# A change to a kernel

A Trainium2 kernel in raw Bass. Each change is traced through the code before it is run; then its result is given, and at the end why.

## The inputs

From the reference program:

~~~python
kernel_name = 'mk_conv_preact_d1_conv_nhwc512_r2_c3d0ce'
_drawn_inputs = setup_inputs
def setup_inputs(seed: int=0):
    np.random.seed(seed)
    _w = jnp.asarray
    def _rec_inputs():
        import jax
        import jax.numpy as jnp
        _gk = jax.random.key(seed)
        x = -0.0003957 + 1 * jax.random.normal(jax.random.fold_in(_gk, 1), (8, 56, 56, 256), jnp.float32)
        return x
    x = _rec_inputs()
    def _L0_conv_setup():
        import jax, jax.numpy as jnp
        import numpy as np
        DIM = 256
        HEADS = 8
        HEAD_DIM = DIM // HEADS
        N_WIN = 7
        TOPK = 4
        SCALE = DIM ** (-0.5)
        def _grid2seq(t, rs):
            B, C, H, W = t.shape
            rh, rw = (H // rs[0], W // rs[1])
            t = t.reshape(B, HEADS, HEAD_DIM, rh, rs[0], rw, rs[1])
            t = t.transpose(0, 1, 3, 5, 4, 6, 2)
            return (t.reshape(B, HEADS, rh * rw, rs[0] * rs[1], HEAD_DIM), rh, rw)
        def _seq2grid(t, rh, rw, rs):
            B, m, nreg, _, d = t.shape
            t = t.reshape(B, m, rh, rw, rs[0], rs[1], d)
            t = t.transpose(0, 1, 6, 2, 4, 3, 5)
            return t.reshape(B, m * d, rh * rs[0], rw * rs[1])
        key = jax.random.key(seed)
        ks = jax.random.split(key, 7)
        B, H, W = (8, 56, 56)
        x = jax.random.normal(ks[0], (B, H, W, DIM), dtype=jnp.float32)
        qkv_w = jax.random.normal(ks[1], (3 * DIM, DIM), dtype=jnp.float32) * DIM ** (-0.5)
        qkv_b = jnp.zeros((3 * DIM,), dtype=jnp.float32)
        lepe_w = jax.random.normal(ks[2], (DIM, 1, 3, 3), dtype=jnp.float32) * 0.1
        lepe_b = jnp.zeros((DIM,), dtype=jnp.float32)
        out_w = jax.random.normal(ks[3], (DIM, DIM), dtype=jnp.float32) * DIM ** (-0.5)
        out_b = jnp.zeros((DIM,), dtype=jnp.float32)
        return {'x': x, 'qkv_w': qkv_w, 'qkv_b': qkv_b, 'lepe_w': lepe_w, 'lepe_b': lepe_b, 'out_w': out_w, 'out_b': out_b}
    _L0_conv_all = _L0_conv_setup()
    _L0_conv_in = {k: v for k, v in _L0_conv_all.items() if k in ('qkv_w', 'qkv_b', 'lepe_w', 'lepe_b', 'out_w', 'out_b')}
    del _L0_conv_all
    return {'x': x, 'L0_conv_qkv_w': _L0_conv_in['qkv_w'], 'L0_conv_qkv_b': _L0_conv_in['qkv_b'], 'L0_conv_lepe_w': _L0_conv_in['lepe_w'], 'L0_conv_lepe_b': _L0_conv_in['lepe_b'], 'L0_conv_out_w': _L0_conv_in['out_w'], 'L0_conv_out_b': _L0_conv_in['out_b']}
def setup_inputs(seed=0):
    import zlib
    import numpy as np
    out = dict(_drawn_inputs(seed))
    spreads = {'L0_conv_qkv_b': (0.0, 0.1), 'L0_conv_lepe_b': (0.0, 0.1), 'L0_conv_out_b': (0.0, 0.1)}
    factors = {}
    for name, (base, spread) in spreads.items():
        noise = np.random.default_rng([zlib.crc32(name.encode()), seed]).standard_normal(out[name].shape)
        drawn = base * np.exp(spread * noise) if base else spread * noise
        out[name] = jnp.asarray(drawn.astype(out[name].dtype))
    for name, factor in factors.items():
        out[name] = (out[name] * factor).astype(out[name].dtype)
    return out
~~~

## The kernel

This version passes the check below. Parts that the changes do not touch are left out, as marked.

~~~python
from contextlib import ExitStack
import concourse.bass as bass
from concourse import mybir
F32 = mybir.dt.float32
U32 = mybir.dt.uint32
ALU = mybir.AluOpType
ACT = mybir.ActivationFunctionType
AX = mybir.AxisListType
P = 128
NB, H, W, C = 8, 56, 56, 256
HEADS, HD = 8, 32
NWIN, TOPK = 7, 4
RS = H // NWIN
RT = RS * RS
NREG = NWIN * NWIN
ROW = RS * W
TOK = H * W
KC = C // P
HG = P // HD
KEYS = TOPK * RT
CH = KEYS // P
PADW = W + 2
TWO = PADW + W
GROUP = C // 32
EPS = 1e-5
SCALE = C ** -0.5
TAPS = 9
MID_TAP = 4
OUTER_TAPS = [t for t in range(TAPS) if t != MID_TAP]
LAST = NWIN - 1
GROUPS = {0: NWIN}
# ... lines 32 to 64 stand in the diff
        def sem(name):
            return ctx.enter_context(nc.semaphore(name))
        wqkv = sb("wqkv", [P, KC, 3 * C])
        wout = sb("wout", [P, KC, C])
# ... lines 69 to 71 left out
        taps = sb("taps", [P, KC, TAPS])
        btap = sb("btap", [P, KC])
        ident = sb("ident", [P, P])
# ... lines 75 to 84 stand in the diff
        k_sel = sb("k_sel", [P, K_SLOTS, KC, KEYS])
        v_sel = sb("v_sel", [P, V_SLOTS, CH, C])
        o_norm = sb("o_norm", [P, 2, P])
        recips = sb("recips", [P, HG, HD])
        recips_t = sb("recips_t", [P, P])
        neg_max = sb("neg_max", [P, 2, HG])
# ... lines 91 to 96 left out
        var2 = sb("var2", [P, KC])
        rstd = sb("rstd", [P, KC])
        neg_half = sb("neg_half", [P, KC])
        shift = sb("shift", [P, KC])
# ... lines 101 to 107 left out
        idx_row = sb("idx_row", [1, 2, TOPK * NREG], U32)
        s_bank = ctx.enter_context(nc.psum_tensor("s_bank", [P, HG, 512], F32))
        pt_bank = ctx.enter_context(nc.psum_tensor("pt_bank", [P, 512], F32))
        o_bank = ctx.enter_context(nc.psum_tensor("o_bank", [P, 512], F32))
        chunk_bank = [ctx.enter_context(nc.psum_tensor(f"chunk_bank{i}", [P, 512], F32)) for i in range(2)]
        early_bank = [chunk_bank[0][:, :], chunk_bank[1][:, :], s_bank[:, 0, :], s_bank[:, 1, :], s_bank[:, 2, :],
# ... lines 114 to 120 stand in the diff
        chunk_full = [sem(f"chunk_full{i}") for i in range(EARLY_BANKS)]
# ... lines 122 to 128 stand in the diff
        mean_done, var_done, rstd_ready, scale_ready = map(
            sem, ("mean_done", "var_done", "rstd_ready", "scale_ready"))
        sums_ready, means_evac, top_done = map(sem, ("sums_ready", "means_evac", "top_done"))
        halo_done, mid_done, lepe_step, lepe_rows = map(sem, ("halo_done", "mid_done", "lepe_step", "lepe_rows"))
        k_sel_done = sem("k_sel_done")
        scores_done, max_done, exp_done, inv_done, o_normed = map(
            sem, ("scores_done", "max_done", "exp_done", "inv_done", "o_normed"))
        recips_done, recips_turned, recips_evac = map(sem, ("recips_done", "recips_turned", "recips_evac"))
        probs_turned, probs_t_evac, attn_done, o_row_done = map(
# ... lines 138 to 140 left out
        def bank_of(kind, n, k):
            return early_bank[place[kind, n, k][0]]
        def wait_bank(eng, kind, n, k):
            i, before = place[kind, n, k]
            if before:
                eng.wait_ge(chunk_free[i], before)
        def wait_full(eng, kind, n, k):
            i, before = place[kind, n, k]
            eng.wait_ge(chunk_full[i], before + 1)
# ... lines 150 to 154 left out
        def free(kind, n, k):
            return chunk_free[place[kind, n, k][0]]
        def wait_x(eng, n):
            eng.wait_ge(x_loaded[n % X_RING], 16 * (n // X_RING + 1))
        def by_region(flat):
            return flat.rearrange("p (g r c) -> p r g c", g=NWIN, r=RS)
        def by_image(flat):
# ... lines 162 to 171 stand in the diff
            words = nc.values_load_multi_w_load_instructions(
                idx_row[0:1, (r // NREG) % 2, first:first + n * TOPK], engines=[engine], min_val=0, max_val=NREG - 1,
# ... lines 174 to 177 left out
        def _(sp):
            def store_values(n):
                b, rr = divmod(n, NWIN)
                for m in range(2):
                    wait_taken(sp, "vt", n, m)
                if b >= 2 and rr == 0:
# ... lines 184 to 195 stand in the diff
                for j in range(TOPK):
                    half = RT * (j % 2)
                    sp.dma_start(v_sel[half:half + RT, r % V_SLOTS, j // 2, :],
                                 kept[:, bass.ds(reg[j] * RS, RS), :]).then_inc(v_sel_in[r % V_SLOTS], 16)
            def load_index(b):
                sp.wait_ge(top_done, b + 1)
                if b >= 2:
                    sp.wait_ge(k_sel_done, NREG * (b - 1))
                sp.dma_start(idx_row[:, b % 2, :], top_idx[:, 0:TOPK]).then_inc(idx_in, 16)
            sp.dma_start(ident[:], ident_d).then_inc(ident_in, 16)
            sp.dma_start(group[:], group_d).then_inc(weights_in, 16)
            sp.dma_start(bqkv[:], b_qkv).then_inc(weights_in, 16)
            sp.dma_start(taps[:], w_tap).then_inc(weights_in, 16)
            sp.dma_start(btap[:], b_tap).then_inc(weights_in, 16)
# ... lines 210 to 232 stand in the diff
        def _(pool):
            key_regions = {}
            def gather_keys(r):
                b = r // NREG
                if r % NREG == 0:
                    pool.wait_ge(idx_in, 16 * (b + 1))
# ... lines 239 to 265 left out
            def halo(n):
# ... lines 267 to 272 left out
                if rr:
                    last = pool.tensor_copy(v_band[:, above, :, RS + 1, 1:1 + W], v_band[:, here, :, 1, 1:1 + W])
                else:
                    last = pool.memset(v_band[:, above, :, RS + 1, 1:1 + W], 0.0)
                if rr < LAST:
                    last = pool.tensor_copy(v_band[:, below, :, 0, 1:1 + W], v_band[:, here, :, RS, 1:1 + W])
                else:
                    last = pool.memset(v_band[:, below, :, 0, 1:1 + W], 0.0)
                    if n == ROWS - 1:
                        last = pool.memset(v_band[:, here, :, RS + 1, 1:1 + W], 0.0)
# ... lines 283 to 292 stand in the diff
                pool.dma_start(resid[:, g % 2, :, :], x[g]).then_inc(resid_in[g % 2], 16)
            def store_row(g):
                wait_taken(pool, "out", g, 0)
                wait_taken(pool, "out", g, 1)
                pool.dma_start(out[g], resid[:, g % 2, :, :]).then_inc(out_stored[g % 2], 16)
            for n in range(X_RING):
                load_x(n)
            pool.memset(neg_half[:], -0.5).then_inc(zeros_done, 1)
            pool.memset(v_band[:, :, :, :, 0:PADW:PADW - 1].rearrange("p b k r c -> p (b k r) c"), 0.0)
# ... lines 302 to 329 stand in the diff
                if not is_row(n):
                    return
                b, rr = divmod(n, NWIN)
                if b >= 2 and rr == 0:
                    act.wait_ge(k_sel_done, NREG * (b - 1))
# ... lines 335 to 338 left out
            def v_out(n, k):
                if not is_row(n):
                    return
                if n >= BANDS and k == 0:
                    act.wait_ge(lepe_rows, n - BANDS + 1)
                wait_full(act, "v", n, k)
                act.activation(v_band[:, n % BANDS, k, 1:1 + RS, 1:1 + W], in_image(bank_of("v", n, k)[:, 0:ROW]),
                               ACT.Identity, bias=bqkv[:, 2 * KC + k:2 * KC + k + 1]).then_inc(free("v", n, k), 1)
# ... lines 347 to 364 stand in the diff
                act.wait_ge(qk_full, b + 1)
                for m in range(2 * KC):
                    ins = act.activation(qk_mean[:, m, :], side(NREG * m, NREG),
                                         ACT.Identity, bias=bqkv[:, m:m + 1], scale=1.0 / RT)
                ins.then_inc(qk_taken, 1)
            def exp(r, u):
# ... lines 371 to 377 left out
            def probs_t_out(r, hf):
                act.wait_ge(probs_turned, 2 * r + hf + 1)
                if r >= 2 and hf == 0:
                    act.wait_ge(attn_done, r - 1)
                act.copy(probs_t[:, r % 2, hf, :], pt_bank[:, :]).then_inc(probs_t_evac, 1)
# ... lines 383 to 405 stand in the diff
                    if is_region(r):
                        probs_t_out(r, 1)
# ... lines 408 to 425 stand in the diff
            def settle(ins):
                own[0] += 1
                ins.then_inc(dve_self, 1)
                dve.wait_ge(dve_self, own[0])
            def prepare():
                dve.wait_ge(weights_in, 16 * N_WEIGHTS)
                dve.tensor_scalar(bq_scaled[:], bqkv[:, 0:KC], SCALE, None, ALU.mult).then_inc(setup_done, 1)
            tap_count = [0]
            tap_at = {}
            def outer_tap(n, i):
# ... lines 436 to 461 left out
            def x_sums(n, k):
# ... lines 463 to 468 left out
                dve.tensor_reduce(x_sum[:, k, rr * NWIN:(rr + 1) * NWIN],
                                  xn[:, k, n % X_RING, :].rearrange("p (r g c) -> p g r c", r=RS, g=NWIN), AX.XY,
                                  ALU.add).then_inc(x_read, 1)
            def normalize(n, k):
                if not is_row(n):
                    return
                dve.wait_ge(scale_ready, n // NWIN + 1)
# ... lines 476 to 484 stand in the diff
            def mean_out(b):
                dve.wait_ge(mean_full, b + 1)
                if b:
                    dve.wait_ge(scale_ready, b)
                dve.tensor_copy(mean[:], side(0, KC)).then_inc(mean_taken, 1)
            def image_var(b):
                dve.wait_ge(mean_taken, b + 1)
                settle(dve.tensor_tensor(dev[:], mv[:, :, 0], mean[:], ALU.subtract))
                settle(dve.tensor_tensor(dev[:], dev[:], dev[:], ALU.mult))
                dve.tensor_tensor(var2[:], dev[:], mv[:, :, 1], ALU.add).then_inc(var_done, 1)
            def image_eps(b):
                dve.wait_ge(var_full, b + 1)
                dve.tensor_scalar(var2[:], side(KC, KC), EPS, None, ALU.add).then_inc(var_eps, 1)
            def image_scale(b):
                dve.wait_ge(rstd_ready, b + 1)
                settle(dve.scalar_tensor_tensor(shift[:], mean[:], -1.0, rstd[:], ALU.mult, ALU.mult))
                dve.tensor_scalar(shift_sum[:], shift[:], float(RT), None, ALU.mult).then_inc(scale_ready, 1)
            def image_sums(b):
                dve.wait_ge(scale_ready, b + 1)
                for k in range(KC):
                    ins = dve.tensor_scalar(xn_sum[:, k, :], x_sum[:, k, :], rstd[:, k:k + 1],
                                            shift_sum[:, k:k + 1], ALU.mult, ALU.add)
                ins.then_inc(sums_ready, 1)
            def affinity_out(b):
                dve.wait_ge(aff_full, b + 1)
                dve.tensor_copy(affinity, side(2 * KC * NREG, NREG)[0:NREG, :]).then_inc(aff_taken, 1)
            def choose(b):
                dve.wait_ge(aff_taken, b + 1)
                if b:
                    dve.wait_ge(idx_in, 16 * b)
                settle(dve.max(top[:], affinity))
                dve.max_index(top_idx[:], top[:], affinity).then_inc(top_done, 1)
# ... lines 517 to 525 left out
            def maximum(r, hf):
                dve.wait_ge(scores_done, r + 1)
                dve.tensor_reduce(neg_max[:, r % 2, 2 * hf:2 * hf + 2], s_bank[:, 2 * hf:2 * hf + 2, 0:KEYS],
                                  AX.X, ALU.max, negate=True).then_inc(max_done, 1)
# ... lines 530 to 532 left out
            def spread(r):
# ... lines 534 to 536 left out
                dve.tensor_copy(recips[:], rdenom[:, r % 2, :].unsqueeze(2).to_broadcast([P, HG, HD])
                                ).then_inc(recips_done, 1)
            def normalize_o(r):
                if r >= 2:
# ... lines 541 to 651 stand in the diff
                    return
                wait_taken(pe, "v", n, 0)
                wait_taken(pe, "v", n, 1)
                wait_bank(pe, "vt", n, m)
                for q in range(2):
                    at = (1 + 2 * (2 * m + q)) * PADW + 1
                    for k in range(KC):
                        two_rows = v_band[:, n % BANDS, k, :, :].rearrange("p r c -> p (r c)")[:, at:at + TWO]
                        last = pe.transpose(bank_of("vt", n, m)[0:TWO, C * q + P * k:C * q + P * (k + 1)],
                                            two_rows, ident[:])
                last.then_inc(full("vt", n, m), 1)
            def group_means(b):
                if b == 0:
                    pe.wait_ge(weights_in, 16 * N_WEIGHTS)
                pe.wait_ge(mean_done, b + 1)
                pe.matmul(side(0, KC), group[:], mv[:, :, 0], start=True, stop=True).then_inc(mean_full, 1)
            def group_vars(b):
                pe.wait_ge(var_done, b + 1)
                pe.matmul(side(KC, KC), group[:], var2[:], start=True, stop=True).then_inc(var_full, 1)
# ... lines 671 to 678 left out
            def affinities(b):
                pe.wait_ge(qk_taken, b + 1)
                for k in range(KC):
                    last = pe.matmul(side(2 * KC * NREG, NREG)[0:NREG, :], qk_mean[:, k, :], qk_mean[:, KC + k, :],
                                     start=(k == 0), stop=(k == KC - 1))
                last.then_inc(aff_full, 1)
            def scores(r):
                g, rc = divmod(r, NWIN)
                pe.wait_ge(k_sel_done, r + 1)
                if rc == 0:
                    wait_taken(pe, "q", g, 0)
# ... lines 690 to 707 stand in the diff
                        at = P * (CH * (u % 2) + c)
                        t = pe.transpose(pt_bank[:, at:at + P], probs[:, u, P * c:P * (c + 1)], ident[:])
                t.then_inc(probs_turned, 1)
            def attend(r):
# ... lines 712 to 716 left out
                for k in range(KC):
                    for c in range(CH):
                        for u in range(HG):
                            head = HG * k + u
                            at = P * (CH * (u % 2) + c) + RT * k
                            last = pe.matmul(o_bank[HD * u:HD * (u + 1), RT * k:RT * (k + 1)],
# ... lines 723 to 725 left out
                last.then_inc(attn_done, 1)
            def turn_recips(r):
                pe.wait_ge(recips_done, r + 1)
                if r:
# ... lines 730 to 755 stand in the diff
                        group_vars(xr // NWIN)
                    elif rc == 4 and last_row and is_row(xr):
                        pe.wait_ge(var_eps, xr // NWIN + 1)
                    if is_region(r + 1):
# ... lines 760 to 795 stand in the diff
    from concourse.bass_utils import run_bass_kernel_spmd as run
# ... lines 797 to 817 left out
~~~

## The check

Each version is built for the chip and then run in the instruction-level simulator with its race detector on. The run must end, and the outputs must be finite and agree with the reference within bounds. A version can fail by a data race, a semaphore race, a deadlock, NaN or inf, wrong values, a read of memory that it has not written, or a refusal by the build. The simulator fills memory that was never written with NaN and refuses most reads of bytes that still belong to an earlier tile.

## Change 1, to the kernel above

~~~diff
--- before.py
+++ after.py
@@ -32,33 +32,57 @@
 LAST_TAP = KC * (TAPS - 1) - KC
 V_SLOTS = 3
 K_SLOTS = 2
-RING = NWIN + 1
-X_RING = NWIN + 2
-LEPE_RING = NWIN + 3
-BANDS = 3
+Q_RING = 2
+X_RING = 2 * NWIN
+LEPE_RING = 4
+BANDS = NWIN + 1
 EARLY_BANKS = 6
 ALL = NB * NREG
 ROWS = NB * NWIN
-A_LEAD = NWIN
-X_LEAD = 2 * NWIN
-def rows_in_order():
-    return range(-X_LEAD - 1, ROWS + 2)
+KV_LEAD = NWIN
+Q_LEAD = 2
+TAP_LEAD = 1
+MID_LEAD = 2
+NORM_LEAD = NWIN + 1
+STAT_LEAD = 2 * NWIN
+LOAD_LEAD = 2 * NWIN + 1
+STEPS = ROWS + 1
+QUARTERS = 2 * KC
+HALF = ROW // 2
+def is_row(n):
+    return 0 <= n < ROWS
+def is_region(r):
+    return 0 <= r < ALL
+def early_order():
+    for n in range(NWIN):
+        yield "v", n
+        if n:
+            yield "vt", n - 1
+    yield "vt", LAST
+    yield "q", 0
+    for n in range(NWIN):
+        yield "k", n
+def step_order(s):
+    kv, out, vt, q = s + KV_LEAD, ("out", s - 1), ("vt", s + KV_LEAD), ("q", s + Q_LEAD)
+    if s % NWIN == LAST:
+        return [("v", kv), ("k", kv), vt, out, q]
+    return [("v", kv), ("k", kv), out, vt, q]
 def chunk_places():
     places = {}
     used = [0] * EARLY_BANKS
-    n = 0
-    for s in rows_in_order():
-        banks = EARLY_BANKS if s < -1 else 2
-        for key in [("v", s + A_LEAD, 0), ("out", s - 2, 1), ("v", s + A_LEAD, 1),
-                    ("k", s + A_LEAD, 1), ("k", s + A_LEAD, 0), ("out", s - 1, 0), ("vt", s + A_LEAD, 1),
-                    ("q", s + A_LEAD + 1, 0), ("vt", s + A_LEAD, 0), ("q", s + A_LEAD + 1, 1)]:
-            if 0 <= key[1] < ROWS:
-                places[key] = (n % banks, used[n % banks])
-                used[n % banks] += 1
-                n += 1
-    return places, used
+    def put(chunks, banks):
+        keys = [(kind, n, k) for kind, n in chunks if is_row(n) for k in range(2)]
+        for i, key in enumerate(keys):
+            places[key] = (i % banks, used[i % banks])
+            used[i % banks] += 1
+    put(early_order(), EARLY_BANKS)
+    early = list(used)
+    put([("q", 1)], 2)
+    for s in range(STEPS):
+        put(step_order(s), 2)
+    return places, early
 def attention_kernel(nc, x, w_qkv, w_out, b_qkv, b_out, w_tap, b_tap, ident_d, group_d, v_dram, out):
-    place, chunks_in = chunk_places()
+    place, early_chunks = chunk_places()
     with ExitStack() as ctx:
         def sb(name, shape, dt=F32):
             return ctx.enter_context(nc.sbuf_tensor(name, shape, dt))
@@ -75,10 +99,10 @@
         group = sb("group", [P, P])
         xn = sb("xn", [P, KC, X_RING, ROW])
         k_all = sb("k_all", [P, 2, KC, TOK])
-        q_all = sb("q_all", [P, RING, KC, NWIN, RT])
+        q_all = sb("q_all", [P, Q_RING, KC, NWIN, RT])
         lepe = sb("lepe", [P, KC, LEPE_RING, ROW])
         v_band = sb("v_band", [P, BANDS, KC, RS + 2, PADW])
-        v_stage = sb("v_stage", [TWO, 4, C])
+        v_stage = sb("v_stage", [TWO, 2, 4, C])
         resid = sb("resid", [P, 2, KC, ROW])
         probs = sb("probs", [P, HG, KEYS])
         probs_t = sb("probs_t", [P, 2, 2, 2 * CH * P])
@@ -114,7 +138,7 @@
                       pt_bank[:, :]]
         ident_in, weights_in, idx_in = map(sem, ("ident_in", "weights_in", "idx_in"))
         x_loaded = [sem(f"x_loaded{i}") for i in range(X_RING)]
-        v_stored = sem("v_stored")
+        v_stored = [sem(f"v_stored{i}") for i in range(2)]
         v_sel_in = [sem(f"v_sel_in{i}") for i in range(V_SLOTS)]
         resid_in = [sem(f"resid_in{i}") for i in range(2)]
         out_stored = [sem(f"out_stored{i}") for i in range(2)]
@@ -122,7 +146,7 @@
         chunk_free = [sem(f"chunk_free{i}") for i in range(EARLY_BANKS)]
         dve_self = sem("dve_self")
         setup_done, zeros_done, edges_clear = sem("setup_done"), sem("zeros_done"), sem("edges_clear")
-        x_read, row_normed = sem("x_read"), sem("row_normed")
+        x_read, early_normed, row_normed = sem("x_read"), sem("early_normed"), sem("row_normed")
         mean_full, var_full, qk_full, qk_taken, aff_full, aff_taken, mean_taken, var_eps = map(
             sem, ("mean_full", "var_full", "qk_full", "qk_taken", "aff_full", "aff_taken", "mean_taken",
                   "var_eps"))
@@ -162,10 +186,6 @@
             return flat.rearrange("p (r g c) -> p r g c", r=RS, g=NWIN)
         def in_image(flat):
             return flat.rearrange("p (r c) -> p r c", c=W)
-        def is_row(n):
-            return 0 <= n < ROWS
-        def is_region(r):
-            return 0 <= r < ALL
         N_WEIGHTS = 7
         def chosen(engine, r, n):
             first = TOPK * (r % NREG)
@@ -184,12 +204,19 @@
                     sp.wait_ge(attn_done, NREG * (b - 1))
                 for h in range(2):
                     sp.dma_start(v_dram[b % 2, h:RS:2, rr * W:(rr + 1) * W, :].rearrange("q t d -> t q d"),
-                                 v_stage[PADW * h:PADW * h + W, :, :]).then_inc(v_stored, 16)
+                                 v_stage[PADW * h:PADW * h + W, n % 2, :, :]).then_inc(v_stored[n % 2], 16)
             value_regions = {}
             def select_values(r):
+                b = r // NREG
+                if r % NREG == 0:
+                    sp.wait_ge(idx_in, 16 * (b + 1))
                 if r % NWIN in GROUPS:
                     value_regions.update(chosen(mybir.EngineType.SP, r, GROUPS[r % NWIN]))
                 reg = value_regions.pop(r)
+                if r % NREG == 0:
+                    n = b * NWIN + LAST
+                    sp.wait_ge(v_stored[0], 32 * (n // 2 + 1))
+                    sp.wait_ge(v_stored[1], 32 * ((n + 1) // 2))
                 if r >= V_SLOTS:
                     sp.wait_ge(attn_done, r - V_SLOTS + 1)
                 kept = v_dram[(r // NREG) % 2]
@@ -210,23 +237,24 @@
             sp.dma_start(wqkv[:], w_qkv.rearrange("(k p) o -> p k o", p=P)).then_inc(weights_in, 16)
             sp.dma_start(wout[:], w_out.rearrange("(k p) o -> p k o", p=P)).then_inc(weights_in, 16)
             sp.dma_start(bout[:], b_out).then_inc(weights_in, 16)
-            for s in rows_in_order():
-                rr = s % NWIN
+            for n in range(NWIN):
+                store_values(n)
+                if n == 3:
+                    load_index(0)
+            select_values(0)
+            select_values(1)
+            for s in range(STEPS):
+                rr, kv = s % NWIN, s + KV_LEAD
                 for rc in range(NWIN):
                     r = s * NWIN + rc
-                    if rc == 0 and is_row(s + A_LEAD - 1) and rr:
-                        store_values(s + A_LEAD - 1)
-                    if rc == 4 and rr == 0 and is_row(s + A_LEAD):
-                        load_index((s + A_LEAD) // NWIN)
-                    if is_region(r + 2) and (r + 2) % NREG >= 2:
+                    if rc == 5 and rr == LAST and is_row(kv):
+                        store_values(kv)
+                    if is_region(r + 2):
                         select_values(r + 2)
-                    if rc == 6 and rr == LAST and is_row(s + A_LEAD):
-                        n = s + A_LEAD
-                        store_values(n)
-                        sp.wait_ge(idx_in, 16 * (n // NWIN + 1))
-                        sp.wait_ge(v_stored, 32 * (n + 1))
-                        select_values(r + 1)
-                        select_values(r + 2)
+                    if rc == 4 and rr == 0 and is_row(kv):
+                        load_index(kv // NWIN)
+                    if rc == 6 and rr != LAST and is_row(kv):
+                        store_values(kv)
             for i in range(2):
                 sp.wait_ge(out_stored[i], 16 * (ROWS // 2))
         @block.gpsimd
@@ -283,10 +311,18 @@
                 last.then_inc(halo_done, 1)
             def load_x(n):
                 if n >= X_RING:
-                    for kind in ("v", "k"):
-                        for k in range(KC):
-                            wait_full(pool, kind, n - X_RING, k)
+                    for k in range(KC):
+                        wait_full(pool, "q", n - X_RING, k)
                 pool.dma_start(xn[:, :, n % X_RING, :], x[n]).then_inc(x_loaded[n % X_RING], 16)
+            def image_rstd(b):
+                pool.wait_ge(var_eps, b + 1)
+                pool.tensor_tensor(rstd[:], var2[:], neg_half[:], ALU.pow).then_inc(rstd_ready, 1)
+            def normalize(n, k):
+                pool.wait_ge(scale_ready, n // NWIN + 1)
+                pool.wait_ge(x_read, 2 * KC * (n + 1))
+                row = xn[:, k, n % X_RING, :]
+                pool.tensor_scalar(row, row, rstd[:, k:k + 1], shift[:, k:k + 1], ALU.mult, ALU.add
+                                   ).then_inc(row_normed, 1)
             def load_resid(g):
                 if g >= 2:
                     pool.wait_ge(out_stored[g % 2], 16 * (g // 2))
@@ -302,28 +338,45 @@
             pool.memset(v_band[:, 0, :, 0, 1:1 + W], 0.0).then_inc(edges_clear, 1)
             pool.wait_ge(zeros_done, 1)
             pool.wait_ge(edges_clear, 1)
-            for s in rows_in_order():
-                if s == -1:
-                    pool.wait_ge(weights_in, 16 * N_WEIGHTS)
+            image_rstd(0)
+            pool.wait_ge(weights_in, 16 * N_WEIGHTS)
+            for n in range(NWIN):
+                halo(n)
+                if n < MID_LEAD:
+                    mid_tap(n, 0)
+                    mid_tap(n, 1)
+            load_x(X_RING)
+            image_rstd(1)
+            gather_keys(0)
+            gather_keys(1)
+            for s in range(STEPS):
+                rr, kv, xr = s % NWIN, s + KV_LEAD, s + STAT_LEAD
                 for rc in range(NWIN):
                     r = s * NWIN + rc
                     if is_region(r + 2):
                         gather_keys(r + 2)
                     if is_region(r - 2):
                         take_region(r - 2)
-                    if rc == 3 and s % NWIN == LAST and is_row(s + X_LEAD):
-                        pool.wait_ge(var_eps, (s + X_LEAD) // NWIN + 1)
-                        pool.tensor_tensor(rstd[:], var2[:], neg_half[:], ALU.pow).then_inc(rstd_ready, 1)
-                    if rc == 0 and X_RING <= s + X_LEAD + 1 < ROWS:
-                        load_x(s + X_LEAD + 1)
-                    if rc == 4 and is_row(s - 2):
-                        store_row(s - 2)
-                    if rc == 5 and is_row(s):
-                        load_resid(s)
-                    if rc in (3, 4) and is_row(s + A_LEAD):
-                        mid_tap(s + A_LEAD, rc - 3)
-                    if rc == 6 and is_row(s + A_LEAD):
-                        halo(s + A_LEAD)
+                    if rc == 0 and is_row(s + LOAD_LEAD):
+                        load_x(s + LOAD_LEAD)
+                    elif rc == 1 and is_row(s + MID_LEAD):
+                        mid_tap(s + MID_LEAD, 0)
+                    elif rc == 2 and is_row(s + MID_LEAD):
+                        mid_tap(s + MID_LEAD, 1)
+                    elif rc == 3:
+                        if rr == LAST and is_row(xr):
+                            image_rstd(xr // NWIN)
+                        if is_row(kv):
+                            halo(kv)
+                    elif rc == 4 and is_row(s + NORM_LEAD):
+                        normalize(s + NORM_LEAD, 1)
+                    elif rc == 5:
+                        if is_row(s + NORM_LEAD):
+                            normalize(s + NORM_LEAD, 0)
+                        if is_row(s):
+                            load_resid(s)
+                    elif rc == 6 and is_row(s - 1):
+                        store_row(s - 1)
         @block.scalar
         def _(act):
             def k_out(n, k):
@@ -347,18 +400,19 @@
             def vt_out(n, m):
                 if not is_row(n):
                     return
-                if n:
-                    act.wait_ge(v_stored, 32 * n)
+                if n >= 2:
+                    act.wait_ge(v_stored[n % 2], 32 * (n // 2))
                 wait_full(act, "vt", n, m)
                 bank = bank_of("vt", n, m)
-                act.copy(v_stage[:, 2 * m:2 * m + 2, :].rearrange("p q c -> p (q c)"), bank[0:TWO, :]).then_inc(free("vt", n, m), 1)
+                act.copy(v_stage[:, n % 2, 2 * m:2 * m + 2, :].rearrange("p q c -> p (q c)"), bank[0:TWO, :]
+                         ).then_inc(free("vt", n, m), 1)
             def q_out(n, k):
                 if not is_row(n):
                     return
-                if n >= RING:
-                    act.wait_ge(scores_done, NWIN * (n - RING + 1))
+                if n >= Q_RING:
+                    act.wait_ge(scores_done, NWIN * (n - Q_RING + 1))
                 wait_full(act, "q", n, k)
-                act.activation(q_all[:, n % RING, k, :, :].rearrange("p g (r c) -> p r g c", r=RS),
+                act.activation(q_all[:, n % Q_RING, k, :, :].rearrange("p g (r c) -> p r g c", r=RS),
                                by_image(bank_of("q", n, k)[:, 0:ROW]), ACT.Identity,
                                bias=bq_scaled[:, k:k + 1], scale=SCALE).then_inc(free("q", n, k), 1)
             def qk_means_out(b):
@@ -383,23 +437,53 @@
             def recips_out(r):
                 act.wait_ge(recips_turned, r + 1)
                 act.copy(recips_t[:], o_bank[:, P:2 * P]).then_inc(recips_evac, 1)
-            for s in rows_in_order():
-                xr, ar = s + X_LEAD, s + A_LEAD
-                if ar == -1:
-                    act.wait_ge(weights_in, 16 * N_WEIGHTS)
-                    act.wait_ge(setup_done, 1)
+            act.wait_ge(weights_in, 16 * N_WEIGHTS)
+            act.wait_ge(setup_done, 1)
+            for n in range(NWIN):
+                v_out(n, 0)
+                v_out(n, 1)
+                if n:
+                    vt_out(n - 1, 0)
+                    vt_out(n - 1, 1)
+                if n == 1:
+                    qk_means_out(0)
+            vt_out(LAST, 0)
+            vt_out(LAST, 1)
+            q_out(0, 0)
+            q_out(0, 1)
+            for n in range(NWIN):
+                k_out(n, 0)
+                k_out(n, 1)
+            for u in range(HG):
+                exp(0, u)
+            q_out(1, 0)
+            q_out(1, 1)
+            for s in range(STEPS):
+                kv, first, last_row = s + KV_LEAD, s % NWIN == 0, s % NWIN == LAST
                 for rc in range(NWIN):
                     r = s * NWIN + rc
-                    if rc == 4:
-                        k_out(ar, 0)
                     if is_region(r):
                         probs_t_out(r, 0)
                     if rc == 0:
-                        q_out(ar, 1)
+                        if first and s:
+                            q_out(s - 1 + Q_LEAD, 0)
+                        if s:
+                            q_out(s - 1 + Q_LEAD, 1)
                     elif rc == 1:
-                        v_out(ar, 0)
-                    elif rc == 6:
-                        vt_out(ar, 0)
+                        v_out(kv, 0)
+                    elif rc == 2:
+                        v_out(kv, 1)
+                    elif rc == 3:
+                        k_out(kv, 0)
+                    elif rc == 4:
+                        k_out(kv, 1)
+                        if last_row:
+                            vt_out(kv, 0)
+                    elif rc == 5:
+                        vt_out(kv, 1 if last_row else 0)
+                    elif not last_row:
+                        vt_out(kv, 1)
+                        q_out(s + Q_LEAD, 0)
                     if is_region(r + 1):
                         exp(r + 1, 0)
                         exp(r + 1, 1)
@@ -408,18 +492,10 @@
                     if is_region(r + 1):
                         exp(r + 1, 2)
                         exp(r + 1, 3)
-                    if rc == 1 and s % NWIN == 0 and is_row(ar):
-                        qk_means_out(ar // NWIN)
-                    if rc == 2:
-                        v_out(ar, 1)
-                    elif rc == 3:
-                        k_out(ar, 1)
+                    if rc == 1 and first and is_row(kv):
+                        qk_means_out(kv // NWIN)
                     if is_region(r):
                         recips_out(r)
-                    if rc == 4:
-                        vt_out(ar, 1)
-                    elif rc == 5:
-                        q_out(ar + 1, 0)
         @block.vector
         def _(dve):
             own = [0]
@@ -476,9 +552,9 @@
                 dve.wait_ge(x_read, 2 * KC * (n + 1))
                 row = xn[:, k, n % X_RING, :]
                 dve.tensor_scalar(row, row, rstd[:, k:k + 1], shift[:, k:k + 1], ALU.mult, ALU.add
-                                  ).then_inc(row_normed, 1)
+                                  ).then_inc(early_normed, 1)
             def image_stats(b):
-                dve.wait_ge(x_read, 2 * KC * NWIN * (b + 1))
+                dve.wait_ge(x_read, 2 * KC * (NWIN * (b + 1) - 1) + KC)
                 for k in range(KC):
                     last = dve.bn_aggr(mv[:, k, :], stats[:, k, :, :])
                 last.then_inc(mean_done, 1)
@@ -541,111 +617,141 @@
                     dve.wait_ge(o_row_done, r - 1)
                 dve.wait_ge(attn_done, r + 1)
                 dve.tensor_tensor(o_norm[:, r % 2, :], o_bank[:, 0:P], recips_t[:], ALU.mult).then_inc(o_normed, 1)
-            for s in rows_in_order():
-                xr, ar = s + X_LEAD, s + A_LEAD
-                now, soon = ar - 2, ar - 1
-                ends_x = s % NWIN == LAST and is_row(xr)
-                begins_a = s % NWIN == 0 and is_row(ar)
-                if ar == -1:
-                    prepare()
+            def row_stats(n):
+                x_moments(n, 0)
+                x_moments(n, 1)
+                x_sums(n, 0)
+                x_sums(n, 1)
+            def image_constants(b):
+                image_stats(b)
+                mean_out(b)
+                image_var(b)
+                image_eps(b)
+                image_scale(b)
+            for n in range(NWIN):
+                row_stats(n)
+            prepare()
+            image_constants(0)
+            for n in range(NWIN):
+                normalize(n, 0)
+                normalize(n, 1)
+            image_sums(0)
+            row_stats(NWIN)
+            row_stats(NWIN + 1)
+            affinity_out(0)
+            choose(0)
+            for i in range(KC * (TAPS - 1)):
+                outer_tap(0, i)
+            for n in range(NWIN + 2, 2 * NWIN):
+                row_stats(n)
+            image_constants(1)
+            normalize(NWIN, 0)
+            normalize(NWIN, 1)
+            image_sums(1)
+            maximum(0, 0)
+            maximum(0, 1)
+            for s in range(STEPS):
+                xr, kv, now = s + STAT_LEAD, s + KV_LEAD, s + TAP_LEAD
+                first, last_row = s % NWIN == 0 and is_row(kv), s % NWIN == LAST
+                ends_x = last_row and is_row(xr)
                 for rc in range(NWIN):
                     r = s * NWIN + rc
-                    if rc == 0 and -A_LEAD <= s < -1:
-                        normalize(ar + 1, 1)
-                        normalize(ar + 1, 0)
-                    if rc == 0:
-                        outer_tap(now, 2)
-                    elif rc == 3:
-                        outer_tap(now, 9)
-                    elif rc == 4:
-                        outer_tap(now, 12)
-                    if rc == 0:
-                        outer_tap(now, 3)
-                        outer_tap(now, 5)
-                    elif rc == 1:
-                        outer_tap(now, 4)
-                        x_moments(xr, 1)
-                    elif rc == 3:
-                        outer_tap(now, 8)
-                    elif rc == 4:
-                        outer_tap(now, 15)
-                    elif rc == 5:
-                        out_half(s - 1, 0)
                     if is_region(r):
                         invert(r)
-                    if rc == 2:
-                        out_half(s - 2, 1)
-                    elif rc == 3:
-                        outer_tap(now, 10)
-                    if is_region(r):
                         spread(r)
                     if is_region(r + 1):
                         maximum(r + 1, 0)
-                    if rc == 2 and begins_a:
-                        affinity_out(ar // NWIN)
+                    if rc == 2 and first:
+                        affinity_out(kv // NWIN)
                     elif rc == 2 and ends_x:
                         mean_out(xr // NWIN)
                     elif rc == 3 and ends_x:
                         image_eps(xr // NWIN)
                     if is_region(r + 1):
                         maximum(r + 1, 1)
-                    if rc == 0:
-                        x_sums(xr, 1)
-                    elif rc == 1:
-                        x_sums(xr, 0)
-                    elif rc == 2 and ends_x:
+                    if rc == 2 and ends_x:
                         image_var(xr // NWIN)
-                    elif rc == 4:
-                        if ends_x:
-                            image_scale(xr // NWIN)
-                        if not -A_LEAD <= s < -1:
-                            normalize(ar + 1, 1)
+                    elif rc == 4 and ends_x:
+                        image_scale(xr // NWIN)
                     if is_region(r - 1):
                         normalize_o(r - 1)
-                    if rc == 1:
-                        outer_tap(now, 7)
+                    if rc == 0:
                         x_moments(xr, 0)
+                        outer_tap(now, 0)
+                        outer_tap(now, 1)
+                    elif rc == 1:
+                        x_moments(xr, 1)
+                        outer_tap(now, 2)
+                        outer_tap(now, 3)
                         if ends_x:
                             image_stats(xr // NWIN)
                     elif rc == 2:
+                        x_sums(xr, 0)
+                        outer_tap(now, 4)
+                        outer_tap(now, 5)
+                        if first:
+                            choose(kv // NWIN)
+                    elif rc == 3:
+                        x_sums(xr, 1)
                         outer_tap(now, 6)
-                        if begins_a:
-                            choose(ar // NWIN)
-                    elif rc == 3:
+                        if last_row:
+                            outer_tap(now, 7)
+                        else:
+                            out_half(s - 1, 0)
+                    elif rc == 4:
+                        if last_row:
+                            out_half(s - 1, 0)
+                        else:
+                            outer_tap(now, 7)
+                        outer_tap(now, 8)
+                        if last_row:
+                            outer_tap(now, 9)
+                        else:
+                            out_half(s - 1, 1)
+                    elif rc == 5:
+                        if last_row:
+                            out_half(s - 1, 1)
+                        else:
+                            outer_tap(now, 9)
+                        outer_tap(now, 10)
                         outer_tap(now, 11)
-                        outer_tap(now, 13)
-                    elif rc == 4:
-                        if not -A_LEAD <= s < -1:
-                            normalize(ar + 1, 0)
-                        outer_tap(now, 14)
-                    elif rc == 5:
-                        outer_tap(soon, 1)
-                        outer_tap(soon, 0)
                         if ends_x:
                             image_sums(xr // NWIN)
+                    else:
+                        for i in range(12, KC * (TAPS - 1)):
+                            outer_tap(now, i)
         @block.tensor
         def _(pe):
             pe.wait_ge(ident_in, 16)
-            def project(kind, n, k, part):
+            def project(kind, n, k, first, last):
                 if not is_row(n):
                     return
                 col = C * ("q", "k", "v").index(kind) + P * k
-                if part == 0:
-                    pe.wait_ge(row_normed, KC * (n + 1))
-                    wait_bank(pe, kind, n, k)
-                ins = pe.matmul(bank_of(kind, n, k)[:, 0:ROW], wqkv[:, part, col:col + P],
-                                xn[:, part, n % X_RING, :], start=(part == 0), stop=(part == KC - 1))
-                if part == KC - 1:
+                for i in range(first, last):
+                    half, part = divmod(i, KC)
+                    cols = slice(HALF * half, HALF * (half + 1))
+                    if i == 0:
+                        if n <= NWIN:
+                            pe.wait_ge(early_normed, KC * (n + 1))
+                        else:
+                            pe.wait_ge(row_normed, KC * (n - NWIN))
+                        wait_bank(pe, kind, n, k)
+                    ins = pe.matmul(bank_of(kind, n, k)[:, cols], wqkv[:, part, col:col + P],
+                                    xn[:, part, n % X_RING, cols], start=(part == 0), stop=(part == KC - 1))
+                if last == QUARTERS:
                     ins.then_inc(full(kind, n, k), 1)
-            def project_out(g, m, part):
+            def project_out(g, m, first, last):
                 if not is_row(g):
                     return
-                if part == 0:
-                    pe.wait_ge(o_row_done, NWIN * (g + 1))
-                    wait_bank(pe, "out", g, m)
-                ins = pe.matmul(bank_of("out", g, m)[:, 0:ROW], wout[:, part, P * m:P * (m + 1)],
-                                lepe[:, part, g % LEPE_RING, :], start=(part == 0), stop=(part == KC - 1))
-                if part == KC - 1:
+                for i in range(first, last):
+                    half, part = divmod(i, KC)
+                    cols = slice(HALF * half, HALF * (half + 1))
+                    if i == 0:
+                        pe.wait_ge(o_row_done, NWIN * (g + 1))
+                        wait_bank(pe, "out", g, m)
+                    ins = pe.matmul(bank_of("out", g, m)[:, cols], wout[:, part, P * m:P * (m + 1)],
+                                    lepe[:, part, g % LEPE_RING, cols], start=(part == 0), stop=(part == KC - 1))
+                if last == QUARTERS:
                     ins.then_inc(full("out", g, m), 1)
             def turn_v(n, m):
                 if not is_row(n):
@@ -690,18 +796,18 @@
                     wait_taken(pe, "q", g, 1)
                 if r == 0:
                     for i in (2, 3, 4):
-                        pe.wait_ge(chunk_free[i], chunks_in[i])
+                        pe.wait_ge(chunk_free[i], early_chunks[i])
                 for u in range(HG):
                     s = slice(HD * u, HD * (u + 1))
                     for k in range(KC):
-                        last = pe.matmul(s_bank[RT * k:RT * (k + 1), u, 0:KEYS], q_all[s, g % RING, k, rc, :],
+                        last = pe.matmul(s_bank[RT * k:RT * (k + 1), u, 0:KEYS], q_all[s, g % Q_RING, k, rc, :],
                                          k_sel[s, r % K_SLOTS, k, :], start=True, stop=True)
                 last.then_inc(scores_done, 1)
             def turn_probs(r, hf):
                 if r or hf:
                     pe.wait_ge(probs_t_evac, 2 * r + hf)
                 else:
-                    pe.wait_ge(chunk_free[5], chunks_in[5])
+                    pe.wait_ge(chunk_free[5], early_chunks[5])
                 pe.wait_ge(exp_done, HG * r + 2 * hf + 2)
                 for u in (2 * hf, 2 * hf + 1):
                     for c in range(CH):
@@ -730,26 +836,48 @@
                     pe.wait_ge(o_normed, r)
                 pe.transpose(o_bank[:, P:2 * P], recips[:].rearrange("p u d -> p (u d)"),
                              ident[:]).then_inc(recips_turned, 1)
-            for s in rows_in_order():
-                xr, ar = s + X_LEAD, s + A_LEAD
+            group_means(0)
+            group_vars(0)
+            for n in range(NWIN):
+                project("v", n, 0, 0, QUARTERS)
+                project("v", n, 1, 0, QUARTERS)
+                if n:
+                    turn_v(n - 1, 0)
+                    turn_v(n - 1, 1)
+                if n == 1:
+                    region_means(0)
+                elif n == 2:
+                    affinities(0)
+            turn_v(LAST, 0)
+            turn_v(LAST, 1)
+            project("q", 0, 0, 0, QUARTERS)
+            project("q", 0, 1, 0, QUARTERS)
+            for n in range(NWIN):
+                project("k", n, 0, 0, QUARTERS)
+                project("k", n, 1, 0, QUARTERS)
+                if n == 3:
+                    group_means(1)
+                elif n == 4:
+                    group_vars(1)
+            pe.wait_ge(aff_taken, 1)
+            pe.wait_ge(var_eps, 2)
+            scores(0)
+            project("q", 1, 0, 0, QUARTERS)
+            project("q", 1, 1, 0, QUARTERS)
+            for s in range(STEPS):
+                xr, kv, qn = s + STAT_LEAD, s + KV_LEAD, s + Q_LEAD
                 first, last_row = s % NWIN == 0, s % NWIN == LAST
                 for rc in range(NWIN):
                     r = s * NWIN + rc
-                    if rc == 3:
-                        project("k", ar, 1, 0)
-                    elif rc == 4:
-                        project("k", ar, 0, 1)
-                    elif rc == 6:
-                        project("q", ar + 1, 0, 1)
                     if is_region(r):
                         turn_probs(r, 0)
                         pe.wait_ge(exp_done, HG * (r + 1))
-                    if rc == 1 and first and is_row(ar):
-                        region_means(ar // NWIN)
-                    elif rc == 2 and first and is_row(ar):
-                        affinities(ar // NWIN)
-                    elif rc == 3 and first and is_row(ar):
-                        pe.wait_ge(aff_taken, ar // NWIN + 1)
+                    if rc == 1 and first and is_row(kv):
+                        region_means(kv // NWIN)
+                    elif rc == 2 and first and is_row(kv):
+                        affinities(kv // NWIN)
+                    elif rc == 3 and first and is_row(kv):
+                        pe.wait_ge(aff_taken, kv // NWIN + 1)
                     elif rc == 2 and last_row and is_row(xr):
                         group_means(xr // NWIN)
                     elif rc == 3 and last_row and is_row(xr):
@@ -760,36 +888,61 @@
                         scores(r + 1)
                     if is_region(r - 1):
                         attend(r - 1)
-                    if rc == 2:
-                        project("v", ar, 1, 0)
-                    elif rc == 4:
-                        project_out(s - 1, 0, 0)
                     if is_region(r):
                         turn_probs(r, 1)
                     if rc == 0:
-                        project("v", ar, 0, 0)
-                        project("v", ar, 0, 1)
+                        project("v", kv, 0, 0, 4)
                     elif rc == 1:
-                        project_out(s - 2, 1, 0)
-                        project_out(s - 2, 1, 1)
+                        project("v", kv, 1, 1, 4)
                     elif rc == 2:
-                        project("v", ar, 1, 1)
+                        project("k", kv, 0, 2, 4)
                     elif rc == 3:
-                        project("k", ar, 0, 0)
+                        project("k", kv, 1, 3, 4)
+                        if last_row:
+                            turn_v(kv, 0)
+                        else:
+                            project_out(s - 1, 0, 0, 2)
                     elif rc == 4:
-                        project_out(s - 1, 0, 1)
-                        turn_v(ar, 1)
+                        if last_row:
+                            turn_v(kv, 1)
+                            project_out(s - 1, 0, 0, 2)
+                        else:
+                            project_out(s - 1, 1, 0, 4)
                     elif rc == 5:
-                        project("q", ar + 1, 0, 0)
+                        if last_row:
+                            project_out(s - 1, 1, 0, 4)
+                        else:
+                            turn_v(kv, 1)
+                            project("q", qn, 0, 0, 2)
                     else:
-                        project("q", ar + 1, 1, 0)
-                        project("q", ar + 1, 1, 1)
+                        if last_row:
+                            project("q", qn, 0, 2, 4)
+                            project("q", qn, 1, 0, 2)
+                        else:
+                            project("q", qn, 1, 0, 2)
                     if is_region(r):
                         turn_recips(r)
-                    if rc == 3:
-                        project("k", ar, 1, 1)
+                    if rc == 0:
+                        project("v", kv, 1, 0, 1)
+                    elif rc == 1:
+                        project("k", kv, 0, 0, 2)
+                    elif rc == 2:
+                        project("k", kv, 1, 0, 3)
+                    elif rc == 3:
+                        if not last_row:
+                            project_out(s - 1, 0, 2, 4)
+                    elif rc == 4:
+                        if last_row:
+                            project_out(s - 1, 0, 2, 4)
+                        else:
+                            turn_v(kv, 0)
                     elif rc == 5:
-                        turn_v(ar, 0)
+                        if last_row:
+                            project("q", qn, 0, 0, 2)
+                        else:
+                            project("q", qn, 0, 2, 4)
+                    else:
+                        project("q", qn, 1, 2, 4)
 def kernel(x, L0_conv_qkv_w, L0_conv_qkv_b, L0_conv_lepe_w, L0_conv_lepe_b, L0_conv_out_w, L0_conv_out_b):
     import numpy as np
     import concourse.bacc as bacc
~~~

### Trace

**1. Inventory, in diff order.**
- Constants: `X_RING` 9→14, `Q_RING` 2 (was `RING` 8), `LEPE_RING` 10→4, `BANDS` 3→8. There are new leads, and `chunk_places` is rebuilt from `early_order` and `step_order`.
- Buffers: `xn`, `q_all`, `lepe` and `v_band` change size, and `v_stage` gains two slots.
- Semaphores: `v_stored` is split in two, and `early_normed` is new.
- SP: stores go by parity, `select_values` carries the index and store waits, and a prologue is added.
- Pool: `load_x` waits on "q" instead of "v" and "k". `image_rstd` and `normalize` are added, with a new prologue and loop.
- Act: slots of `v_stage` and `q_all`, prologue, loop order.
- DVE: `early_normed`, one wait count in `image_stats`, prologue, loop.
- PE: projections cut into quarters over column halves, prologue, loop, early bank counts.

**2. Space.** Changed buffers in bytes per partition:
- `xn` 2·14·448·4 = 50176 (was 32256)
- `q_all` 2·2·7·64·4 = 7168 (was 28672)
- `lepe` 14336 (was 35840)
- `v_band` 8·2·10·58·4 = 37120 (was 13920)
- `v_stage` 8192 (was 4096)

The sum goes from 114784 to 116992, a growth of 2208. Adding the other printed large buffers gives about 208128: `wqkv` 6144, `wout` 2048, `k_all` 50176, `resid` 7168, `probs` 4096, `probs_t` 8192, `k_sel` 4096, `v_sel` 6144, `group`, `ident`, `o_norm` and the two recips buffers. The Trainium skill's SBUF page gives about 208 KiB usable, 212992. The hidden declarations are small ones (`stats`, `x_sum`, `xn_sum`, `qk_mean`), and `idx_row` is 1568. Their exact total cannot be formed, but an estimate near 3900 fits.

**3. Two halves in one bank.** `project` runs i = 0..3 as half 0 part 0 (start), half 0 part 1 (stop), then half 1 part 0 (start), half 1 part 1 (stop). Could the second start damage half 0? Per the Trainium skill's PSUM page, first_mm clears bits over the whole bank, not data. Half 0 is complete by then, so its sums survive. Between quarters of v1 other matmuls run, but in other banks. The values are sound.

**4. Bank order in a middle step, s = 10 (rr = 3).** Places run v, k, out, vt, q, with chunk k in bank k.
- PE rc0: v0, v1[0]. rc1: v1[1:4], k0[0:2], which needs v0 evacuated; Act does that at rc1.
- rc2: k0[2:4], k1[0:3], after Act's `v_out(kv,1)` at rc2.
- rc3: k1[3], out0, after `k_out(kv,0)`.
- rc4: out1 after `k_out(kv,1)`, then vt0 after DVE's `out_half(s-1,0)` at rc3.
- rc5: vt1 after `out_half(s-1,1)` at rc4, then q0 after `vt_out(kv,0)`.
- rc6: q1 after `vt_out(kv,1)`.

No cycle arises.

**5. The last row of an image, s = 13.** Places run v, k, vt, out, q. PE issues vt0 at rc3, vt1 and out0 at rc4, out1 and q0[0:2] at rc5, then the rest of q at rc6. Act evacuates vt0 at rc4 and vt1 at rc5. DVE takes out0 at rc4 and out1 at rc5. Act takes q0 at the next rc0 through `if first and s`. The orders agree.

**6. Rings in the steady state.**
- `q_out(s+2,0)` at rc6 waits for `scores_done` 7(s+1). PE issued scores(7s+6) at rc5, so slot s%2 is free.
- `lepe` holds rows s+2 (mid), s+1 (outer), s (regions) and s-1 (output): four slots. The waits inside `mid_tap` are left out.
- `v_band`: `v_out(s+7)` waits for `lepe_rows` ≥ s, met in step s-1. Halo(s+7) writes the top halo of slot s%8, whose row s was also finished in step s-1. The halo waits are left out.

**7. Stores by parity.** For b = 0, n = 6: `v_stored[0]` ≥ 32·4 = 128 covers rows 0, 2, 4, 6, and `v_stored[1]` ≥ 32·3 = 96 covers 1, 3, 5. For n = 13: 32·7 = 224 on both. Act at n = 2 waits for 32 on slot 0, row 0's two DMAs. The last step stays consistent: s = 56 projects and stores row 55.

**8. Normalisation counts.** Rows 0..7 raise `early_normed` on DVE to 2·8 = 16, and `n <= NWIN` asks for KC·(n+1), at most 16. Row 8 is the first from Pool (s = 0, `NORM_LEAD` 8) and asks `row_normed` ≥ 2·(8-7) = 2. Both chunks are covered. Pool's `tensor_scalar` works in SBUF only, so its operands are legal. `image_stats` asks 4·6+2 = 26 for image 0: 24 from six whole rows and two from row 6's moments, provided `x_moments` raises `x_read` once each. That body is left out.

**9. Who still reads `xn` when `load_x` overwrites it?** The new guard is only `wait_full(pool, "q", n - X_RING, k)`. In the loop, `load_x(s+15)` waits on q of row s+1. For s = 0 that is row 1, whose q projection PE issues after all seven early k projections. For later rows, k(n) is issued at step n-7 and q(n) at step n-2, so q is the last reader and matmuls complete in order.

The prologue call is `load_x(X_RING)`, n = 14, slot 14 % 14 = 0, waiting on q(0,0) and q(0,1). PE's prologue runs v0..v6 with the vt chunks, then `project("q", 0, 0, ...)`, `project("q", 0, 1, ...)`, and only then `project("k", 0, ...)`. Row 0's k projection therefore comes after q(0), and it reads `xn[:, part, 0, cols]`, the same slot 0.

**10. Can the waits count something later?** Early chunks number v and vt 0..27, so q(0,0) is 28 in bank 4 and q(0,1) is 29 in bank 5. Each has four predecessors, so the waits are `chunk_full[4]` ≥ 5 and `chunk_full[5]` ≥ 5. k(0,0) is chunk 30 in bank 0 and k(0,1) chunk 31 in bank 1. Neither touches those semaphores. The thresholds are met before k(0) has issued.

**11. Does any earlier Pool wait order it?** Before `load_x(14)`, Pool runs `image_rstd(0)`, `weights_in`, halo(0..6) and mid_tap(0..1). Their visible data come from v bands, which need only the v projections. The following `image_rstd(1)` is issued after the DMA. PE's k(0) has no wait involving that DMA, and the old guard naming "k" has been removed. Pool may be slow with its halo copies, but slowness gives no order. The DMA write of row 14 and the matmul reads of row 0 in slot 0 are left unordered. If the write lands early, k of row 0 is also wrong.

**12. Weighing.** Bank orders, counters and later ring reuses close. The single open place is the prologue's `load_x(X_RING)` against `project("k", 0, ...)`. It is unordered on every schedule, so the race detector should report it before any value comparison. The forecast is a data race on `xn` slot 0.

Verdict before the run: it fails with a data race (chance of passing: 6 in 100).

### Result

The version failed with a data race.

~~~text
RaceCondition: Single-core race (core 0)
WRITE(xn) without proper synchronization with prior op READ(xn) which is PE instruction #137, but this WRITE is only synchronized with PE instructions through #132. The current op is SDMA packets on SWDGE queue 0 (qPoolDynamic) engines 0,1,2,3,4,5,6,7,8,9,10,11,12,13,14,15 (#14 on engine 0).
Prior Instruction I-50850 :  PE Matmult wait:S[chunk_free1]>=5 out=[dt.float32@chunk_bank1_set:[[512, 128], [1, 224]]] in=[dt.float32@xn_set:[[12544, 128], [1, 224]], dt.float32@wqkv_set+384:[[1536, 128], [1, 128]]] start_tensor_calc=True stop_tensor_calc=False tile_size=(128, 128) tile_position=(0, 0) 
Current Instruction I-16525 :  PL DMACopy wait:S[chunk_full5]>=5 out=[dt.float32@xn_set:[[12544, 128], [6272, 2], [1, 448]]] in=[dt.float32@x_dram_set+1605632:[[448, 256], [1, 1], [1, 448]]] queue=qPoolDynamic mode=Copy oob_is_err=True cce_op=AluOpType.bypass single_packet=False ant_dge_precooked=False  update:S[x_loaded0]+=16
~~~

## Trying a fix

Steps 9 to 11 found this fault. The DMA write waiting for `chunk_full5` >= 5 is `load_x(X_RING)`, ordered only through PE #132, q(0,1). Read #137, into `chunk_bank1` with `wqkv` offset 384, starts k(0,1). `load_x` must wait for both k chunks.

~~~diff
--- before.py
+++ after.py
@@ -312,6 +312,7 @@
             def load_x(n):
                 if n >= X_RING:
-                    for k in range(KC):
-                        wait_full(pool, "q", n - X_RING, k)
+                    for kind in ("q", "k"):
+                        for k in range(KC):
+                            wait_full(pool, kind, n - X_RING, k)
                 pool.dma_start(xn[:, :, n % X_RING, :], x[n]).then_inc(x_loaded[n % X_RING], 16)
             def image_rstd(b):
~~~

k(0,0) and k(0,1) are the sixth chunks in banks 0 and 1, so the new waits ask for 6 and cover every read of row 0. PE issues k(0) right after q(0), with no dependence on this load, so no deadlock should arise. Later rows keep both waits, already due by then. No space changes. The main risk is a second fault among the halo, tap or ring waits in left-out lines. Chance of passing: 77 in 100.

The patched version passed the check.

The run confirms that the added waits close the prologue race, and it shows no second fault; the patched version was not run on a chip. The patch cures the fault and keeps the change. "`load_x` must wait for both k chunks" is too strong: PE completes matmuls in order, so k(0,1) alone would do. `image_rstd(1)` gains no new dependence from it: it waits for `var_eps` >= 2, which follows `group_vars(1)`, and PE issues that after k(4). No other place needs mending.

## Why change 1 failed

A refill of a ring slot has to be ordered after every read of the old row, and a wait on q covers k only where PE issues k first. In the first kernel `for kind in ("v", "k")` protected the slot, since there q of a row was issued before k. The rule comes from the message and the code. A chip is exposed too: the Trainium skill's DMA page leaves ordering to semaphore waits, and none covers k(0).

The trace in hindsight. Steps 9 to 11 decided it, and what they say of `load_x(X_RING)` and k(0) holds. Recounted, two side statements, in steps 6 and 9, are off, and neither touches the verdict. Step 6 puts `lepe_rows` ≥ s in step s-1, but `now = s + TAP_LEAD` finishes row s-1, the s-th row, in step s-2 (row 0 in the prologue), so that wait is likely met a step earlier than stated; where the count is raised is left out. Step 9's "k(n) is issued at step n-7" holds only from row 7 on, since the k projections of rows 2 to 6 are in PE's prologue; q is still the later reader. Step 2 rested on a guess for the hidden buffers ("an estimate near 3900 fits"); the run reached simulation, so the space doubt is settled. Steps 6 and 8 left the waits inside `mid_tap`, the halo waits and the `x_moments` body unread; the patched version passes with only the guard changed, which settles those for the check.

To carry over. When a ring's refill guard names only the last reader, check that this reader is last in the prologue as well as in the steady loop, above all where the prologue issues the projections in another order.
